# A change to a kernel

A Trainium2 kernel in Tile. Each change is traced through the code before it is run; then its result is given, and at the end why.

## The inputs

From the reference program:

~~~python
kernel_name = 'mk_adj_preln_d1_adj_256_c98efe'
def setup_inputs(seed: int = 0):
    np.random.seed(seed)
    _w = jnp.asarray
    def _rec_inputs():
        import jax
        import jax.numpy as jnp
        _gk = jax.random.key(seed)
        x = 7.22e-05 + 1 * jax.random.normal(jax.random.fold_in(_gk, 1), (32, 512, 256), jnp.float32)
        _w = (1.0 + jnp.arange(512, dtype=jnp.float32)) ** -0.5
        _w = _w / _w.mean()
        _pij = jnp.clip(0.0625 * _w[:, None] * _w[None, :], 0.0, 1.0)
        _a = jax.random.uniform(jax.random.fold_in(_gk, 2), (32, 512, 512)) < _pij
        _a = jnp.logical_or(_a, jnp.swapaxes(_a, -1, -2))
        _a = jnp.logical_or(_a, jnp.eye(512, dtype=bool))
        _af = _a.astype(jnp.float32)
        adj = _af
        return x, adj
    x, adj = _rec_inputs()
    def _L0_gnn_setup():
        import jax, jax.numpy as jnp
        import numpy as np
        from jax import lax
        DIM = 256
        EPS = 1e-05
        def _bn(h, g, b, m, v):
            scale = g / jnp.sqrt(v + EPS)
            return h * scale[None, :, None] + (b - m * scale)[None, :, None]
        def _conv1d(h, w, pad):
            return lax.conv_general_dilated(h, w, window_strides=(1,), padding=[(pad, pad)], dimension_numbers=('NCH', 'OIH', 'NCH'))
        key = jax.random.key(seed)
        ks = jax.random.split(key, 16)
        bs, n, d = (16, 2048, DIM)
        s = 0.05
        return {'x': jax.random.normal(ks[0], (bs, n, d), jnp.float32), 'mask': jnp.ones((bs, n, n), jnp.float32), 'w_se': jax.random.normal(ks[1], (3, d), jnp.float32) * s, 'b_se': jnp.zeros((3,), jnp.float32), 'conv1_w': jax.random.normal(ks[2], (d, d, 1), jnp.float32) * s, 'bn1_g': jnp.ones((d,), jnp.float32), 'bn1_b': jnp.zeros((d,), jnp.float32), 'bn1_m': jnp.zeros((d,), jnp.float32), 'bn1_v': jnp.ones((d,), jnp.float32), 'conv2_w': jax.random.normal(ks[3], (d, d, 17), jnp.float32) * s, 'bn2_g': jnp.ones((d,), jnp.float32), 'bn2_b': jnp.zeros((d,), jnp.float32), 'bn2_m': jnp.zeros((d,), jnp.float32), 'bn2_v': jnp.ones((d,), jnp.float32), 'w_msg': jax.random.normal(ks[4], (d, d), jnp.float32) * s, 'b_msg': jnp.zeros((d,), jnp.float32), 'w_ih': jax.random.normal(ks[5], (3 * d, 2 * d), jnp.float32) * s, 'b_ih': jnp.zeros((3 * d,), jnp.float32), 'w_hh': jax.random.normal(ks[6], (3 * d, d), jnp.float32) * s, 'b_hh': jnp.zeros((3 * d,), jnp.float32)}
    _L0_gnn_all = _L0_gnn_setup()
    _L0_gnn_in = {k: v for k, v in _L0_gnn_all.items() if k in ('w_se', 'b_se', 'conv1_w', 'bn1_g', 'bn1_b', 'bn1_m', 'bn1_v', 'conv2_w', 'bn2_g', 'bn2_b', 'bn2_m', 'bn2_v', 'w_msg', 'b_msg', 'w_ih', 'b_ih', 'w_hh', 'b_hh', )}
    del _L0_gnn_all
    return {
        "x": x,
        "adj": adj,
        "L0_gnn_w_se": _L0_gnn_in["w_se"],
        "L0_gnn_b_se": _L0_gnn_in["b_se"],
        "L0_gnn_conv1_w": _L0_gnn_in["conv1_w"],
        "L0_gnn_bn1_g": _L0_gnn_in["bn1_g"],
        "L0_gnn_bn1_b": _L0_gnn_in["bn1_b"],
        "L0_gnn_bn1_m": _L0_gnn_in["bn1_m"],
        "L0_gnn_bn1_v": _L0_gnn_in["bn1_v"],
        "L0_gnn_conv2_w": _L0_gnn_in["conv2_w"],
        "L0_gnn_bn2_g": _L0_gnn_in["bn2_g"],
        "L0_gnn_bn2_b": _L0_gnn_in["bn2_b"],
        "L0_gnn_bn2_m": _L0_gnn_in["bn2_m"],
        "L0_gnn_bn2_v": _L0_gnn_in["bn2_v"],
        "L0_gnn_w_msg": _L0_gnn_in["w_msg"],
        "L0_gnn_b_msg": _L0_gnn_in["b_msg"],
        "L0_gnn_w_ih": _L0_gnn_in["w_ih"],
        "L0_gnn_b_ih": _L0_gnn_in["b_ih"],
        "L0_gnn_w_hh": _L0_gnn_in["w_hh"],
        "L0_gnn_b_hh": _L0_gnn_in["b_hh"],
    }
~~~

## The kernel

This version passes the check below. Parts that the changes do not touch are left out, as marked.

~~~python
from contextlib import ExitStack
import concourse.bass as bass
import concourse.tile as tile
from concourse import mybir
from concourse.masks import make_identity
from concourse._compat import with_exitstack
F32 = mybir.dt.float32
BF16 = mybir.dt.bfloat16
AF = mybir.ActivationFunctionType
ALU = mybir.AluOpType
PSUM = bass.MemoryType.PSUM
P = 128
EPS = 1e-5
# ... lines 14 to 20 left out
_COL = {}
# ... lines 22 to 26 left out
G = 4
U = 29
Q = 18
STARTS = (0, 116, 252, 388, 523, 658, 793, 928)
# ... lines 31 to 33 left out
TURNED = 8
LEAD = 9
LONE = 6
HALF = 256
ORDER = (3, 0, 4, 2, 1)
GSCALE = (0.5, -0.5, -1.0 / 6.0, 1.0 / 6.0, 1.0)
@with_exitstack
def kernel_body(
    ctx: ExitStack,
    tc: tile.TileContext,
    x: bass.AP,
    adj: bass.AP,
    vecs: bass.AP,
    b_se: bass.AP,
    b_msg: bass.AP,
    w_se: bass.AP,
    w_msg: bass.AP,
    conv1_w: bass.AP,
    conv2_w: bass.AP,
    w_ih: bass.AP,
    w_hh: bass.AP,
    out: bass.AP,
):
    nc = tc.nc
    B, N, D = x.shape
    NT = N // P
    ND = D // P
    NH, NZ, RV = ND * UG, 2 * ND * UG, ND * (UG + 1)
    def sizes(g):
        nu = STARTS[g + 1] - STARTS[g]
        return nu, ND * nu, 2 * ND * nu, ND * (nu + 1)
    now = 0.0
    LAG = 0.17
    BUSY = 0.5
    HAND = 0.04
    MADE, BORN = {}, {}
    def region(a):
        step = a.ap[0][0]
        size = 1 + sum((c - 1) * s for s, c in a.ap[1:])
        if a.tensor.name in ON_PSUM:
            return 0, P, 0, N
        if a.tensor.name in ON_DRAM or step == 0:
            return 0, 1, a.offset, a.offset + size + step * (a.ap[0][1] - 1)
        p, f = divmod(a.offset, step)
        return p, p + a.ap[0][1], f, f + size
    def met(name, r):
        for k, end in MADE.get(name, {}).items():
            if k[0] < r[1] and r[0] < k[1] and k[2] < r[3] and r[2] < k[3]:
                yield k, end
    def released(name):
        return max([BORN.get(name, 0.0), *MADE.get(name, {}).values()])
    def done(*tiles):
        at = 0.0
        for a in tiles:
            for k, end in met(a.tensor.name, region(a)):
                if k[4]:
                    at = max(at, end + HAND)
        return at
    def after(who, outs, ins):
        at = 0.0
        for a in ins:
            for k, end in met(a.tensor.name, region(a)):
                if k[4]:
                    at = max(at, end if k[5] == who else end + HAND)
        for a in outs:
            at = max(at, BORN.get(a.tensor.name, 0.0))
            for k, end in met(a.tensor.name, region(a)):
                if k[5] != who:
                    at = max(at, end + HAND)
        return at
    def note(who, outs, ins, end):
        for a in ins:
            MADE.setdefault(a.tensor.name, {})[(*region(a), False, who)] = end
        for a in outs:
            r, known = region(a), MADE.setdefault(a.tensor.name, {})
            for k, _ in list(met(a.tensor.name, r)):
                if r[0] <= k[0] and k[1] <= r[1] and r[2] <= k[2] and k[3] <= r[3]:
                    del known[k]
            known[(*r, True, who)] = end
    class Pool:
        def __init__(self, pool, bufs, on_dram=False, on_psum=False):
# ... lines 115 to 117 left out
        def tile(self, shape, dtype, **more):
            t = self.pool.tile(shape, dtype, **more)
            self.made.append(t.tensor.name)
            BORN[t.tensor.name] = self.born
            if self.on_psum:
                ON_PSUM.add(t.tensor.name)
            if self.on_dram:
                ON_DRAM.add(t.tensor.name)
            elif "name" in more:
                ring = self.rings.setdefault(more["name"], [])
                n = more.get("bufs", self.bufs)
                if len(ring) >= n:
                    BORN[t.tensor.name] = released(ring[-n]) + HAND
                ring.append(t.tensor.name)
            return t
        def over(self):
            return max(map(released, self.made)) + HAND
        def free(self, name, bufs=None):
            ring, n = self.rings.get(name, []), bufs or self.bufs
            return released(ring[-n]) + HAND if len(ring) >= n else 0.0
    ON_DRAM, ON_PSUM = set(), set()
    def pool_of(where, name, bufs, **more):
        pool = where.enter_context(tc.tile_pool(name=name, bufs=bufs, **more))
        return Pool(pool, bufs, more.get("space") == bass.MemoryType.DRAM, more.get("space") == PSUM)
    const = pool_of(ctx, "const", 1)
    front = pool_of(ctx, "front", 2)
    cv = pool_of(ctx, "cv", 1)
    dram = pool_of(ctx, "dram", 1, space=bass.MemoryType.DRAM)
# ... lines 146 to 151 left out
    def elements(t):
        n = 1
        for k in t.shape[1:]:
# ... lines 155 to 157 left out
    class Engine:
        def __init__(self, name, engine, fixed, each, tail):
            self.name, self.engine, self.free = name, engine, 0.9
            self.fixed, self.each, self.tail = fixed, each, tail
        def dma_start(self, dst, src, **more):
            run = 4 * min(dst.ap[-1][1], src.ap[-1][1])
            name = "P" if self.name == "POOL" else "H"
            lanes = LANES.setdefault(name, [0.0] * 8)
            at = max(self.free, after("DMA", [dst], [src]), lanes[0])
            if name == "P":
                issue = (1.56 if more else 0.66) if run < 512 else 0.78 if run == 1024 else 0.55
# ... lines 169 to 172 left out
            flow = (self.free + (2.6 if name == "P" else 1.85), 4 * elements(dst) * dst.shape[0] / rate)
            FLOW.append(flow)
# ... lines 175 to 179 left out
                if (arrives, cost) == flow:
                    break
            lanes.pop(0)
            lanes.append(end)
            end += 1.0
            note("DMA", [dst], [src], end)
            self.engine.dma_start(dst, src, **more)
            return end
        def __getattr__(self, op):
# ... lines 189 to 195 stand in the diff
                if self.name == "ACT" and len(some) > 1 and some[1].tensor.name not in ON_PSUM:
                    fixed += 0.025
# ... lines 198 to 204 stand in the diff
    pool, sp = Engine("POOL", nc.gpsimd, 1.1, 0.0003, 0.0), Engine("SP", nc.sync, 0.0, 0.0, 0.0)
    narrow = False
    def on_pe(out, ins, took):
        nonlocal now
        now = max(now, after("PE", [out], ins)) + took
        more = 0.15 if took < 0.1 and elements(out) > P else 0.0
        note("PE", [out], ins, now + 0.163 + more)
    def matmul(ps, lhsT, rhs, **more):
        nonlocal narrow
        few = lhsT.shape[0] < 32
        on_pe(ps, [lhsT, rhs], (0.065 if few else max(0.2235, 0.005 + elements(ps) / 600.0)) + 0.1 * (few != narrow))
        narrow = few
        nc.tensor.matmul(ps, lhsT, rhs, **more)
# ... lines 218 to 226 left out
        nc.tensor.matmul(ps, a, identb, start=True, stop=True)
# ... lines 228 to 232 left out
    def matmul_sum(ps, pairs):
        for i, (lhsT, rhs) in enumerate(pairs):
            matmul(ps, lhsT, rhs, start=(i == 0), stop=(i == len(pairs) - 1))
# ... lines 236 to 238 left out
    def later(t, f):
        LATER.append((t, f))
        LATER.sort(key=lambda e: e[0])
    def settle():
        while LATER:
            LATER.pop(0)[1]()
    STORES = []
    def store_at(t, dst, src):
        todo = [lambda: pool.dma_start(dst, src)]
# ... lines 248 to 250 left out
        STORES.append(run)
        later(t, run)
    def settle_stores():
        while STORES:
            STORES.pop(0)()
    XS, HT, HB, HR, HR_AT, HG, XN, XR = {}, {}, {}, {}, {}, {}, {}, {}
    NORMS, NORM_AT, HTS = {}, {}, []
    scaled = set()
    HD = {b: dram.tile([P, ND, N], F32, name=f"hd{b}") for b in range(B)}
    XD_ = {b: dram.tile([N, D], F32, name=f"xd{b}") for b in range(TURNED, B)}
# ... lines 261 to 263 left out
    def fetch(b, xs=None):
        if xs is None:
            pool_ = prep if b % 2 and b < TURNED else front
            xs = pool_.tile([P, NT, D], F32, name="x_sb" if pool_ is front else "x_odd", bufs=1)
        XS[b] = xs
        step = NT // 2 if b == 0 else NT
        for c in range(0, NT, step):
# ... lines 271 to 273 left out
    def load(b, xs=None):
        if b not in XS:
            fetch(b, xs)
        NORMS[b] = norm(b)
        NORM_AT[b] = done(XS[b])
    def row_free():
        return len(HTS) < 2 or not (HTS[-2] in HR or HTS[-2] is None and turning)
# ... lines 281 to 283 left out
    def load_row(b):
        if b not in HR and row_free():
            HTS.append(b)
            settle_stores()
            HR[b] = front.tile([P, ND, N], F32, name="hT", bufs=2)
            sp.dma_start(HR[b], HD[b])
            HR_AT[b] = done(HR[b])
    def load_graph(b):
        if b < B and b not in HG and begun > b:
            settle_stores()
            HG[b] = front.tile([P, ND, N], F32, name="hTg", bufs=1)
            sp.dma_start(HG[b], HD[b])
    def load_gates(b):
        if b >= B or b in HB:
            return
        settle_stores()
        HB[b] = late.tile([P, ND, N], F32, name="hTb", bufs=2)
        sp.dma_start(HB[b], HD[b])
        HB_AT[b] = done(HB[b])
    def load_conv(b):
        if b < B and b not in XC and evacuated.get(b, 1e9) <= now:
            XC[b] = late.tile([P, ND, N], F32, name="xconv", bufs=2)
            sp.dma_start(XC[b], CD[b])
            XC_AT[b] = done(XC[b])
    def residual(b):
        if b not in XC or b in RES or now < max(XC_AT.get(b, 1e9), HB_AT.get(b, 1e9)):
            return
        dve.tensor_tensor(XC[b], XC[b], HB[b], op=ALU.add)
# ... lines 312 to 316 left out
    def load_sums(b):
        if b < B and b not in XN:
            settle_stores()
# ... lines 320 to 322 left out
            XN_AT[b] = done(XN[b])
    prep_ctx = ExitStack()
    prep = pool_of(prep_ctx, "prep", 1)
# ... lines 326 to 329 left out
    w1 = const.tile([P, ND, D], F32, name="w1")
    sp.dma_start(w1, conv1_w)
    wraw = prep.tile([P, ND, 2, 3, 3, D], F32, name="wraw")
    pool.memset(wraw[:, :, 0, 0, 0, :], 0.0)
    wflat = wraw.rearrange("p i a b c o -> p i (a b c) o")
    wmsg = const.tile([P, ND, D + 3], F32, name="wmsg")
    bmsg = const.tile([P, D + 3], F32, name="bmsg")
    ident = const.tile([P, P], F32, name="ident")
    make_identity(nc, ident)
    identb = const.tile([P, P], BF16, name="identb")
# ... lines 340 to 349 stand in the diff
        rsqrt(rs, vec[:, _COL["bn1_v"] : _COL["bn1_v"] + 2 * ND])
        return rs
    def bn_affine(rs):
        g, bb, m = (vec[:, _COL[f"bn1_{k}"] : _COL[f"bn1_{k}"] + 2 * ND] for k in "gbm")
        sc = const.tile([P, 2 * ND], F32, name="bn_scale")
        sh = const.tile([P, 2 * ND], F32, name="bn_shift")
        dve.tensor_tensor(sc, g, rs, op=ALU.mult)
        t = const.tile([P, 2 * ND], F32, name="bn_t")
        dve.tensor_tensor(t, m, sc, op=ALU.mult)
        dve.tensor_tensor(sh, bb, t, op=ALU.subtract)
# ... lines 360 to 364 left out
        at = input_of(g)
        for b in range(B + 1):
            v = U * b - STARTS[g]
            if 0 <= v <= sizes(g)[0]:
                pool.memset(at[:, : Q if v == sizes(g)[0] else LEAD, :, v : v + 1], 0.0)
                if v > 0:
                    pool.memset(at[:, Q - 1 : Q, :, v - 1 : v], 0.0)
    zeros(0)
    class Graphs:
        def __init__(self):
            self.masks, self.asked = {}, 0
            self.augr = front.tile([P, NT, 4, 32], BF16, name="augr", bufs=1)
            self.augl = front.tile([P, NT, 32], BF16, name="augl", bufs=1)
            pool.memset(self.augr, 0.0)
            pool.memset(self.augl, 0.5)
            self.left = front.tile([P, P], BF16, name="left", bufs=1)
            self.rightb = front.tile([P, N], BF16, name="rightb", bufs=1)
            self.right = front.tile([P, N], F32, name="right", bufs=1)
        def ask(self, more):
            for k in range(self.asked, min(self.asked + more, NT * B)):
                b, c = k // NT, k % NT
                m = self.masks[b, c] = front.tile([P, N], F32, name="m_sb", bufs=4)
                rows = adj[b].rearrange("(k i) m -> i k m", i=32)
                if b < TURNED:
                    sp.dma_start(m, adj[b, c * P : (c + 1) * P, :])
                for g in range(P // 32 if b >= TURNED else 0):
                    at = c * P + 32 * g
                    sp.dma_start(
                        m[32 * g : 32 * g + 32, :].rearrange("i (k j) -> i k j", j=32),
                        rows[:, :, at : at + 32],
                    )
                self.asked = k + 1
    gr = Graphs()
    def norm(b):
        xs = XS[b]
        st = front.tile([P, NT, 6], F32, name="st")
        mv = front.tile([P, NT, 2], F32, name="mv")
# ... lines 402 to 408 stand in the diff
                rsqrt(rstd[:, c + 1 - step : c + 1], mv[:, c + 1 - step : c + 1, 1])
            if c % 2:
# ... lines 411 to 422 stand in the diff
                        xs[:, c, :], xs[:, c, :], rstd[:, c : c + 1], shift[:, c : c + 1],
                        op0=ALU.mult, op1=ALU.add,
                    )
                    yield max(act.free, dve.free) + LAG
                    continue
                act.activation(
                    xs[:, c, :], xs[:, c, :], AF.Identity if b < TURNED else AF.Relu,
                    bias=shift[:, c : c + 1], scale=rstd[:, c : c + 1],
                )
                if c % 2 and c < NT - 1:
                    yield act.free + LAG if b != 1 else 0.0
    def norm_some(b):
        if now < NORM_AT[b] or b in scaled and act.free > now + BUSY:
            return False
        NORM_AT[b] = next(NORMS[b], NORM_AT[b])
        if NORMS[b].gi_frame is None:
# ... lines 439 to 441 left out
    def norm_t(b, d):
        xn = XS[b]
        if d == 0:
            settle_stores()
            HT[b] = front.tile([P, ND, N], F32, name="hT", bufs=2)
        ps = bank()
        for c in range(NT):
# ... lines 449 to 455 left out
    def conv1(g, b, o):
        hT = HT[b] if g == 0 else HR[b]
        v0, at = U * b - STARTS[g], input_of(g)
# ... lines 459 to 461 left out
        ps = bank()
# ... lines 463 to 467 left out
        parts = [
            (slice(LEAD, Q), first, full - first, Q * first),
            (slice(0, LEAD), max(first, 1), min(last + 1, U) - max(first, 1), Q * max(first, 1) - LEAD),
        ]
        for q, v, k, n in parts:
            src = bass.AP(ps.tensor, ps.offset + n - n0, [ps.ap[0], (1, LEAD), (Q, k)])
            act.activation(
                at[:, q, o, v0 + v : v0 + v + k], src, AF.Relu,
                bias=bn1_sh[:, o : o + 1], scale=bn1_sc[:, o : o + 1],
            )
        if last == U:
            act.activation(
                at[:, LEAD : LEAD + N - Q * full, o, v0 + full], ps[:, Q * full - n0 : n1 - n0],
                AF.Relu, bias=bn1_sh[:, o : o + 1], scale=bn1_sc[:, o : o + 1],
            )
    def fives(src, n, rv, new, again=None):
        flat = src.rearrange("p q e -> p (q e)")
        def get(k, some=n):
            return src[:, k : k + 3 * some - 2 : 3, :]
        def sub(dst, a, b):
            if n == 2 and a > 2:
                dve.tensor_tensor(dst, over(a), get(b) if b < 3 else over(b), op=ALU.subtract)
                return
            some = n if a < 3 else n - 1
            dve.tensor_tensor(dst[:, :some, :], get(a, some), get(b, some), op=ALU.subtract)
            if a > 2:
                at = [src[:, 3 * n - 3 + b, :], flat[:, (b - 3) * rv + 1 : (b - 2) * rv + 1]]
                dve.tensor_tensor(
                    dst[:, some, :], flat[:, (a - 3) * rv + 1 : (a - 2) * rv + 1], at[b > 2],
                    op=ALU.subtract,
                )
        def over(k):
            e = src[:, k, :]
            return bass.AP(e.tensor, e.offset, [e.ap[0], (1 - 3 * rv, 2), (1, rv)])
        def less2(dst, a, b):
            dve.scalar_tensor_tensor(dst, a, -2.0, b, op0=ALU.mult, op1=ALU.add)
        d1 = new()
        sub(d1, 3, 1)
        yield d1
        t = new()
        sub(t, 2, 0)
        yield None
        less2(t, t, d1)
        yield t
        if not again:
            t = new()
        sub(t, 4, 2)
        yield None
        less2(t, d1, t)
        yield t
        f2 = new()
        sub(f2, 3, 2)
        yield None
        t = new()
# ... lines 522 to 525 left out
        less2(f2, get(1), f2)
        yield f2
    def fives_alone(src, n, rv, t):
        flat = src.rearrange("p q e -> p (q e)")
        def each(op, ks):
            for m, some in ((slice(0, n - 1), None), (n - 1, flat)):
                def part(k):
                    if k is None:
                        return t[:, m, :]
                    if some is None or k < 3:
                        return src[:, k : k + 3 * n - 5 : 3, :] if some is None else src[:, 3 * n - 3 + k, :]
                    return flat[:, (k - 3) * rv + 1 : (k - 2) * rv + 1]
                op(t[:, m, :], *[part(k) for k in ks])
        def whole(op, ks):
            op(t, *[t if k is None else src[:, k : k + 3 * n - 2 : 3, :] for k in ks])
        def minus(a, b):
            op = lambda dst, x, y: dve.tensor_tensor(dst, x, y, op=ALU.subtract)
            (each if max(k for k in (a, b) if k is not None) > 2 else whole)(op, (a, b))
        def times(by):
            op = lambda dst, x, y: dve.scalar_tensor_tensor(dst, x, by, y, op0=ALU.mult, op1=ALU.add)
            def run(a, b):
                (each if max(k for k in (a, b) if k is not None) > 2 else whole)(op, (a, b))
# ... lines 548 to 554 left out
        ):
            for k, (op, a, b) in enumerate(steps):
                op(a, b)
                yield t if k == len(steps) - 1 else None
    def phases(name, n, rv, bufs):
        t = cv.tile([P, n * RV], F32, name=name, bufs=bufs)
        return t[:, : n * rv].rearrange("p (q e) -> p q e", e=rv)
    def x1_of(where, rv):
        t = where.tile([P, 6 * RV], F32, name="x1", bufs=1)
        return t[:, : 6 * rv].rearrange("p (q e) -> p q e", e=rv)
    def operands(g):
        rv = sizes(g)[3]
        h = h1[:, : Q * rv].rearrange("p (q e) -> p q e", q=Q)
        if g == 0:
            more = iter([cv, prep] * 2)
            firsts = fives(h, 6, rv, lambda: x1_of(next(more), rv), again=True)
        else:
            firsts = fives_alone(h, 6, rv, x1_of(cv, rv))
        for x1 in firsts:
            yield None
            if x1 is not None:
                yield from fives(x1, 2, rv, lambda: phases("x2", 2, rv, 6))
    def ends(x2, rv):
        xd = phases("xd", 2, rv, 2)
        d0 = x2[:, 0, :]
        d02 = bass.AP(d0.tensor, d0.offset, [d0.ap[0], (1, 2), (1, rv)])
        dve.tensor_tensor(
            xd, d02, x2[:, 1:2, :].to_broadcast([P, 2, rv]), op=ALU.subtract
# ... lines 583 to 602 stand in the diff
    FIRST_FAST = 0
    W_BASE, taken = [], 0
    def new_w():
        nonlocal taken
        taken += 1
        return cv.tile([P, ND, D], F32, name="w", bufs=RING)
    def store_w(dst, src):
        later(act.free + 0.3, lambda: pool.dma_start(dst, src))
    def store_sum(dst, a, b):
        def first():
            end = pool.dma_start(dst, a)
            later(end + 4.0, lambda: pool.dma_start(dst, b, accum_op=ALU.add))
# ... lines 615 to 658 stand in the diff
                WS.append(w)
                W_AT.append(act.free + LAG)
                yield 0.0
    def weights_again():
        for m in range(25, 25 * NG):
            W_BASE.append(taken)
            w = {}
            for k in (1,) if m % 25 == LONE else (2, 0, 1):
                yield
                w[k] = new_w()
                sp.dma_start(w[k], WD[m % 25][:, k])
            WS.append(w)
            W_AT.append(done(*(w.values() if isinstance(w, dict) else [w])))
    again = weights_again()
    def load_weights(done):
        while len(WS) >= 25 and taken < done + RING and next(again, 0) is None:
# ... lines 675 to 678 left out
    read = 0
    def sum_all(to=1e9):
        nonlocal summed_to
        while SUMS and summed_to < to:
            summed_to += 1
            SUMS.pop(0)[1]()
    def summed(g):
        nonlocal read
        y = None
        _, nh, nz, _ = sizes(g)
        def columns(name, **more):
            return cv.tile([P, NZ], F32, name=name, **more)[:, :nz]
        def add(dst, a, b, op=ALU.add):
            SUMS.append((sums_at, lambda: dve.tensor_tensor(dst, a, b, op=op)))
        def onto(f, z, op=ALU.add):
            SUMS.append((
                sums_at, lambda: dve.tensor_tensor(y[:, :, f], y[:, :, f], z, op=op)
            ))
        def more(dst, a, k, b, op=ALU.add):
            SUMS.append((
                sums_at, lambda: dve.scalar_tensor_tensor(dst, a, k, b, op0=ALU.mult, op1=op)
            ))
        def both(dst, ps):
            nonlocal bank_at, sums_at
            if len(ps) == 1:
                act.activation(dst, ps[0], AF.Copy)
            else:
                for k, half in enumerate(ps):
                    n = half.shape[-1]
                    act.activation(dst[:, k * n : (k + 1) * n], half, AF.Copy)
# ... lines 709 to 711 left out
        for j1 in ORDER:
# ... lines 713 to 722 left out
            add(z[:, 0, :], z[:, 0, :], n3)
            got = yield
            both(z[:, 2, :], got)
            more(z[:, 2, :], n3, 4.0, z[:, 2, :])
# ... lines 727 to 732 left out
            add(n2, n1, n2, ALU.subtract)
            more(n1, n1, 2.0, n2, ALU.subtract)
            add(zends, zends, n1[:, None, :].to_broadcast([P, 2, nz]))
            more(z[:, 1, :], n3, 2.0, n2)
            read = summed_to + len(SUMS)
            if j1 == 3:
                def first(z=z):
                    nonlocal y
                    y = cv.tile([P, 9 * NZ], F32, name="y")[:, : 9 * nz].rearrange("p (e f n) -> p e f n", e=3, f=3)
                    for f in range(3):
                        later(dve.free + 0.1, lambda f=f: act.activation(
                            y[:, :, f], z, AF.Copy, scale=float(1 << f)
                        ))
                SUMS.append((None, first))
            elif j1 in (0, 4):
                onto(j1 // 2, z)
            else:
                for f in range(3):
                    onto(f, z, ALU.subtract if (f, j1) == (1, 2) else ALU.add)
        SUMS.append((sums_at, lambda: EVAC.extend(
# ... lines 753 to 758 left out
    def evacuate():
# ... lines 760 to 763 left out
        nu, nh, _, _ = sizes(g)
# ... lines 765 to 783 left out
        act.activation(
            part.rearrange("p (u h k) -> p k h u", h=2, k=9),
            ys[:, :, :, c : c + last - first],
            AF.Identity, bias=bn2_sh[:, o : o + 1], scale=bn2_sc[:, o : o + 1],
        )
        PARTS.append(1e9)
# ... lines 790 to 808 left out
    xs = all_operands()
    def operand_some():
# ... lines 811 to 815 left out
        got = next(xs)
        if got is not None:
            X2.append(got)
            X_AT.append(dve.free + LAG)
# ... lines 820 to 823 left out
    def prepare_some():
# ... lines 825 to 827 left out
        prepare_at = next(prepare)
        return True
    def convolution():
        nonlocal at_product, cps, wide, in_product, pair
        def product(ps, *terms, clear=(True, True)):
            for o in range(ND):
                pairs = [
                    (w[k][:, i, o * P : (o + 1) * P], t[:, at + i * (nu + 1) : at + i * (nu + 1) + nu])
                    for k, t, at in terms
                    for i in range(ND)
                ]
                for n, (lhsT, rhs) in enumerate(pairs):
                    matmul(
                        ps[:, o * nu : (o + 1) * nu], lhsT, rhs,
                        start=(n == 0 and clear[o]), stop=(n == len(pairs) - 1),
                        skip_group_check=True,
                    )
        done = None
        def hand():
            nonlocal done, in_product
            in_product = False
            if done is not None:
                got, done = done, None
                sums.send(got)
        for g in range(NG):
            sums = summed(g)
            next(sums)
            nu, nh, nz, rv = sizes(g)
# ... lines 856 to 861 left out
            for n in range(25):
# ... lines 863 to 868 left out
                if late is None and len(WS) >= 25 and len(X2) >= 25 and begun >= TURNED and gathered >= DIRECT and prep.over() <= now + 1.0:
                    late_pools()
                yield lambda: len(X2) > m and len(WS) > m
                for k in (m, m + 1):
                    if 25 <= k < len(X2) and k not in XD and k % 25 != LONE:
                        XD[k] = ends(X2[k], sizes(k // 25)[3])
                        X_AT[k] = dve.free + LAG
                yield max(X_AT[m], W_AT[m], bank_at if g > 0 else 0.0)
                if exp_waits:
                    yield lambda: not exp_waits
                    yield bank_at
# ... lines 880 to 890 stand in the diff
                    if n == LONE:
                        for k in range(2):
                            product(ps[k], (1, x2[:, 1 - k, :], k), clear=(True, False))
                    else:
                        product(ps[0], (2, x2[:, 1, :], 0), clear=(True, False))
                        act.activation(ps[1], ps[0], AF.Copy)
                        yield act.free + LAG
                        load_weights(W_BASE[m] + 1)
                        for k in range(2):
                            product(ps[k], (k, XD[m][:, k, :], 0), clear=(False, False))
                        del XD[m]
                WS[m] = X2[m] = None
                done = ps if g > 0 else [ps]
                if g > 0:
                    later(now + 0.3, hand)
                at_product = m + 1
                yield now
                if g > 0:
                    yield lambda: done is None
            hand()
    def late_pools():
# ... lines 912 to 914 left out
        late.born = prep.over()
        whh = late.tile([P, ND, 3 * D], F32, name="whh")
        wih = late.tile([P, 2 * ND, 3 * D], F32, name="wih")
        sp.dma_start(whh, w_hh)
        sp.dma_start(wih, w_ih)
        wsum = late.tile([P, 3, 3, D], F32, name="wsum")
        tsum = [
            [late.tile([P, n, HALF], F32, name=f"t{k}_{j}") for j, n in enumerate((2, 1, 1))]
# ... lines 923 to 925 left out
    def weight_sums():
        for k, w in enumerate((whh, wih[:, :ND], wih[:, ND:])):
            a11, a12 = w[:, 0, :D], w[:, 1, :D]
            a21, a22 = w[:, 0, D : 2 * D], w[:, 1, D : 2 * D]
            s1, s2, s4 = (wsum[:, k, j, :] for j in range(3))
            dve.tensor_tensor(s1, a21, a22, op=ALU.add)
            dve.tensor_tensor(s2, s1, a11, op=ALU.subtract)
            dve.tensor_tensor(s4, a12, s2, op=ALU.subtract)
            dve.tensor_tensor(a21, a11, a21, op=ALU.subtract)
# ... lines 935 to 938 left out
    def data_sums(b):
        for source, steps in enumerate(((0, 1), (2,))):
            step = T_STEP.get((b, source), 0)
# ... lines 942 to 945 left out
            if sums_free[n > 1] != b or (HB_AT, RES, XN_AT)[k].get(b, 1e9) > now:
# ... lines 947 to 949 left out
            if n == 0:
                dve.tensor_tensor(
                    t13, t[:, :, HALF:], t[:, 0, :].rearrange("p (h n) -> p h n", h=2),
                    op=ALU.subtract,
                )
            elif n == 1:
                dve.tensor_tensor(t2[:, 0], t[:, 1, HALF:], t13[:, 0], op=ALU.subtract)
            else:
                dve.tensor_tensor(t4[:, 0], t[:, 1, :HALF], t2[:, 0], op=ALU.subtract)
            T_STEP[b, source] = step + 1
            if k > 0:
                T_AT[b, n, source] = dve.free + 0.3
    def messages(b, msg, c):
        ps = bank()[:, : D + 3]
        matmul_sum(ps, [(HG[b][:, i, c * P : (c + 1) * P], wmsg[:, i, :]) for i in range(ND)])
        dve.tensor_tensor(msg[:, c, : D + 3], ps, bmsg, op=ALU.add)
        if c % 2:
            m = msg[:, c - 1 : c + 1, :D]
            later(dve.free + 0.3, lambda: act.activation(m, m, AF.Relu))
    def factors(msg):
        augl, augr, v = gr.augl, gr.augr, msg[:, :, D:]
        s = v[:, :, :3]
        sq = front.tile([P, NT, 4], F32, name="sq", bufs=1)
        parts = front.tile([P, NT, 3, 4], BF16, name="parts", bufs=1)
        dve.scalar_tensor_tensor(sq[:, :, :3], s, -1.0, s, op0=ALU.mult, op1=ALU.mult)
        dve.tensor_reduce(v[:, :, 3:4], sq[:, :, :3], axis=mybir.AxisListType.X, op=ALU.add)
        dve.tensor_copy(parts[:, :, 0, :], v)
        dve.tensor_tensor(sq, v, parts[:, :, 0, :], op=ALU.subtract)
        dve.tensor_copy(parts[:, :, 1, :], sq)
        dve.tensor_tensor(parts[:, :, 2, :], sq, parts[:, :, 1, :], op=ALU.subtract)
        dve.tensor_copy(
            augl[:, :, :27].rearrange("p c (k m i) -> p c k m i", k=3, i=3),
            parts[:, :, None, :, :3].to_broadcast([P, NT, 3, 3, 3]),
        )
        dve.tensor_copy(
            augr[:, :, 0, :27].rearrange("p c (k m i) -> p c k m i", k=3, i=3),
            parts[:, :, :, None, :3].to_broadcast([P, NT, 3, 3, 3]),
        )
        dve.tensor_copy(augr[:, :, 0, 27:30], parts[:, :, :, 3])
        dve.tensor_copy(augr[:, :, 1:, :], augr[:, :, :1, :].to_broadcast([P, NT, 3, 32]))
    def factors_t():
        settle_stores()
        ps = bank()
        turn_parts(ps[:, :P], gr.augl.rearrange("p c k -> p (c k)"))
        act.activation(gr.left, ps[:, :P], AF.Copy)
        ps = bank()
        for c in range(NT):
            turn_parts(ps[:, c * P : (c + 1) * P], gr.augr[:, c].rearrange("p r k -> p (r k)"))
        act.activation(gr.rightb, ps, AF.Copy)
    def kernel_exp(at, msg):
# ... lines 1000 to 1006 left out
        for c in range(NT):
            k = slice(32 * c, 32 * c + 30)
            matmul(
                pss[c], gr.left[k, :], gr.rightb[k, :], start=True, stop=True,
                tile_position=(32 * c, 0),
            )
        for c in range(NT):
            act.activation(at[:, c, :], pss[c], AF.Exp, scale=2.0, bias=msg[:, c, D + 3 :])
    def masked(b, at, c):
        if (b, c) not in gr.masks:
            gr.ask(NT * b + c + 1 - gr.asked)
        if b < TURNED:
            m, ps = gr.masks.pop((b, c)), bank()
            for k in range(NT):
                turn(ps[:, k * P : (k + 1) * P], m[:, k * P : (k + 1) * P])
            part = at[:, :, c * P : (c + 1) * P]
            dve.tensor_tensor(part, ps.rearrange("p (k n) -> p k n", k=NT), part, op=ALU.mult)
            later(now + 1.0, lambda: gr.ask(1))
            return
        dve.transpose(gr.right, gr.masks.pop((b, c)))
        if c > 0:
            gr.ask(1)
        dve.tensor_tensor(at[:, c, :], gr.right, at[:, c, :], op=ALU.mult)
    def gather(b, msg, at, d):
        ps = bank()
        matmul_sum(ps, [(msg[:, c, d * P : (d + 1) * P], at[:, c, :]) for c in range(NT)])
        sums = gr.right if d == 0 else at[:, 0, :]
        act.activation(sums, ps, AF.Copy)
        store_at(act.free + 0.4, ND_[b, d], sums)
    XB = x.rearrange("b (k i) d -> b i k d", i=32)
    OB = out.rearrange("b (k i) d -> b i k d", i=32)
# ... lines 1038 to 1048 left out
    def begin(b):
        nonlocal begun, turning
        if b >= TURNED:
            yield lambda: b not in NORMS
            yield NORM_AT[b]
            xs = XS.pop(b)
            pool.dma_start(XD_[b].rearrange("(c p) d -> p c d", p=P), xs)
            yield done(XD_[b])
            xb = xs.rearrange("p c d -> p (c d)").rearrange("p (o n) -> p o n", o=ND)
            for o in range(ND):
                blocks(xb[:, o, :], XD_[b].rearrange("(k i) d -> i k d", i=32), o)
            yield max(done(xb), front.free("hT", 2))
            yield row_free
            HTS.append(None)
            settle_stores()
            HT[b] = front.tile([P, ND, N], F32, name="hT", bufs=2)
# ... lines 1065 to 1080 left out
        HTS.append(None)
# ... lines 1082 to 1129 left out
        at = front.tile([P, NT, N], F32, name="at", bufs=1)
# ... lines 1131 to 1152 left out
    def gates(b):
# ... lines 1154 to 1167 left out
        def products(ps, o, g, ks, then=None, of=None, clear=True):
            sources = ((whh, 0), (wih, 0), (wih, ND))
            of = of or ks
            for k in ks:
                w, at = sources[k]
                for i in range(ND):
                    matmul(
                        ps, w[:, at + i, cols(o, g)], hT[:, i, :] if k == 0 else x_in[2 * k - 2 + i],
                        start=(clear and k == of[0] and i == 0), stop=(k == of[-1] and i == ND - 1),
                        skip_group_check=True,
# ... lines 1178 to 1183 left out
        def mix_next(r, ps_n, z, o, s):
            MIXED[0] += 1
            act.activation(
                r[:, s], ps_n[:, s], AF.Tanh,
                bias=vec[:, _COL["b_ih"] + 2 * ND + o : _COL["b_ih"] + 2 * ND + o + 1],
# ... lines 1189 to 1220 left out
        def store(y, o, s):
            for g in range(P // 32):
                at = slice(32 * g, 32 * g + 32)
                dst = OB[b][:, s.start // 32 : s.stop // 32, o * P + 32 * g : o * P + 32 * g + 32]
                src = y[at, s].rearrange("i (k j) -> i k j", j=32)
# ... lines 1226 to 1254 left out
        def unit(o):
# ... lines 1256 to 1273 left out
            halves, r_made = [], []
# ... lines 1275 to 1300 left out
            if fast:
# ... lines 1302 to 1319 left out
                def given(i, g):
# ... lines 1321 to 1406 left out
                def new(k, i, end, ps_h=ps_h, o=o):
                    matmul(
                        ps_h, wih[:, k * ND + i, cols(o, 2)], x_in[2 * k + i],
                        start=False, stop=end, skip_group_check=True,
                    )
# ... lines 1412 to 1421 left out
            if not fast:
# ... lines 1423 to 1437 left out
                else:
                    parts = []
# ... lines 1440 to 1493 left out
        for n, some in sorted(first, key=lambda e: e[0]):
# ... lines 1495 to 1601 left out
    now = max(5.0, done(ident))
    keep_warm(16)
    load(0)
    while 0 in NORMS:
# ... lines 1606 to 1626 left out
        at = (b - 2) * NT * D
# ... lines 1628 to 1667 left out
_OUT = ((32, 512, 256), "float32")
# ... lines 1669 to 1673 left out
def kernel(**inputs):
# ... lines 1675 to 1679 left out
    given = {k: _np.asarray(v) for k, v in inputs.items()}
# ... lines 1681 to 1696 left out
    for name, a in sent.items():
        a = _np.ascontiguousarray(a)
        arrays[f"in_{name}_dram"] = a
        args.append(nc.dram_tensor(f"in_{name}_dram", a.shape, _mybir.dt.from_np(a.dtype), kind="ExternalInput").ap())
    shape, dtype = _OUT
    args.append(nc.dram_tensor("out_0_dram", shape, _mybir.dt.from_np(_np.dtype(dtype)), kind="ExternalOutput").ap())
# ... lines 1703 to 1706 left out
~~~

## The check

Each version is built for the chip and then run in the instruction-level simulator with its race detector on. The run must end, and the outputs must be finite and agree with the reference within bounds. A version can fail by a data race, a semaphore race, a deadlock, NaN or inf, wrong values, a read of memory that it has not written, or a refusal by the build. The simulator fills memory that was never written with NaN and refuses most reads of bytes that still belong to an earlier tile. Tile gives a tile its slot at its first write; tiles of one tag take their slots in the order in which the code first writes them, while other ready work may be reordered; a deadlock over slots is found when the kernel is built. The race detector takes semaphore waits and drains, with what follows from them, as order. Queue order serves between TensorE's matmuls and transposes, except in the row-tile case below; on another engine it does not order a compute instruction's write after an earlier compute instruction's read, whatever the distance. It also counts as data races, when nothing orders them, two engines on one PSUM bank and 32-partition quadrant, reads included; two matmuls from different row tiles of one tiling mode into one bank and quadrant; and two Pool instructions in which different Q7 cores both read or both write the same 16 partitions, the cores being counted from each operand's start partition. A wait on an engine's compute instruction covers its earlier compute instructions. Most reads of SBUF or PSUM bytes last written under another tensor's name are refused, padding included.

## Change 1, to the kernel above

~~~diff
--- before.py
+++ after.py
@@ -189,7 +189,8 @@
             def issue(*tiles, **more):
                 some = [t for t in tiles if hasattr(t, "ap")]
                 given = [v for k, v in more.items() if k in ("bias", "scale") and hasattr(v, "ap")]
-                at = max(self.free, after(self.name, some[:1], some[1:] + given))
+                outs = some[:1] + [v for k, v in more.items() if k == "accum_out"]
+                at = max(self.free, after(self.name, outs, some[1:] + given))
                 wide = some[0].ap[-1][0] > 8 and self.name == "ACT"
                 each = self.each * (1.95 if wide else 1.0)
                 fixed = 0.04 if op == "memset" else self.fixed
@@ -198,7 +199,8 @@
                 if len(some) > 1 and some[0].dtype == some[1].dtype == BF16:
                     each = 0.3 * each
                 self.free = at + fixed + each * max(elements(t) for t in some) + 0.1 * len(given)
-                note(self.name, some[:1], some[1:] + given, self.free + self.tail)
+                self.free += 0.2 * (len(outs) - 1)
+                note(self.name, outs, some[1:] + given, self.free + self.tail)
                 getattr(self.engine, op)(*tiles, **more)
             return issue
     dve, act = Engine("DVE", nc.vector, 0.066, 0.00106, 0.115), Engine("ACT", nc.scalar, 0.05, 0.00087, 0.12)
@@ -340,10 +342,13 @@
     dve.tensor_copy(identb, ident)
     mhalf = const.tile([P, 4], F32, name="mhalf")
     pool.memset(mhalf, -0.5)
-    def rsqrt(dst, var):
+    def rsqrt(dst, var, scale=None):
         n = dst.shape[-1]
         t = front.tile([P, 4], F32, name="veps")
-        dve.tensor_scalar(t[:, :n], var, EPS, None, op0=ALU.add)
+        if scale is None:
+            dve.tensor_scalar(t[:, :n], var, EPS, None, op0=ALU.add)
+        else:
+            dve.tensor_scalar(t[:, :n], var, scale, EPS, op0=ALU.mult, op1=ALU.add)
         pool.tensor_tensor(dst, t[:, :n], mhalf[:, :n], op=ALU.pow)
     def bn_scales():
         rs = const.tile([P, 2 * ND], F32, name="bn_rs")
@@ -402,7 +407,25 @@
         rstd = front.tile([P, NT], F32, name="rstd")
         shift = front.tile([P, NT], F32, name="shift")
         step = NT // 2 if b == 0 else NT
-        for c in range(NT):
+        if G <= b < TURNED:
+            sq = prep.tile([P, D], F32, name="sq_out", bufs=1)
+            less, sums = mv[:, :, 0], st[:, :, 0]
+            for c in range(NT):
+                act.activation(xs[:, c, :], xs[:, c, :], AF.Copy, accum_out=sums[:, c : c + 1])
+                yield act.free if c % 2 else 0.0
+            dve.tensor_scalar(less, sums, -1.0 / D, None, op0=ALU.mult)
+            yield dve.free + 0.2
+            for c in range(NT):
+                act.activation(
+                    sq, xs[:, c, :], AF.Square, bias=mv[:, c, 0:1], accum_out=mv[:, c, 1:2]
+                )
+                yield act.free if c % 2 else 0.0
+            rsqrt(rstd, mv[:, :, 1], 1.0 / D)
+            yield done(rstd) + 0.3
+            dve.tensor_tensor(shift, less, rstd, op=ALU.mult)
+            scaled.add(b)
+            yield dve.free + 0.2
+        for c in range(0 if G <= b < TURNED else NT):
             dve.bn_stats(st[:, c, :], xs[:, c, :])
             dve.bn_aggr(mv[:, c, :], st[:, c, :])
             if (c + 1) % step == 0:
@@ -411,12 +434,13 @@
                 yield done(rstd) + 0.3 if c == NT - 1 and b != 1 else 0.0
         for c0 in range(0, NT, step):
             k = slice(c0, c0 + step)
-            dve.scalar_tensor_tensor(
-                shift[:, k], mv[:, k, 0], -1.0, rstd[:, k], op0=ALU.mult, op1=ALU.mult
-            )
-            if b != 1:
-                scaled.add(b)
-            yield dve.free + 0.2 if b != 1 else 0.0
+            if b not in scaled:
+                dve.scalar_tensor_tensor(
+                    shift[:, k], mv[:, k, 0], -1.0, rstd[:, k], op0=ALU.mult, op1=ALU.mult
+                )
+                if b != 1:
+                    scaled.add(b)
+                yield dve.free + 0.2 if b != 1 else 0.0
             for c in range(c0, c0 + step):
                 if b == 0 and c % 2:
                     dve.tensor_scalar(
@@ -583,20 +607,28 @@
         )
         return xd
     WD = [dram.tile([P, 3, ND, D], F32, name=f"wd{n}") for n in range(25)]
-    def taps_of(get, new, inplace):
+    def taps_of(src, new, inplace, parts):
+        def get(k, s):
+            return src[:, s, k] if len(src.shape) == 4 else src[:, s, :, k]
         t = new()
-        dve.scalar_tensor_tensor(t, get(1), 2.0, get(0), op0=ALU.mult, op1=ALU.add)
-        dve.scalar_tensor_tensor(t, get(2), 4.0, t, op0=ALU.mult, op1=ALU.add)
+        for s in parts:
+            dve.scalar_tensor_tensor(t[:, s], get(1, s), 2.0, get(0, s), op0=ALU.mult, op1=ALU.add)
+            dve.scalar_tensor_tensor(t[:, s], get(2, s), 4.0, t[:, s], op0=ALU.mult, op1=ALU.add)
+            yield None
         yield t
-        yield get(0)
-        yield get(2)
+        yield get(0, slice(0, 2 * ND))
+        yield get(2, slice(0, 2 * ND))
         t = new()
-        dve.tensor_tensor(t, get(0), get(1), op=ALU.subtract)
-        dve.tensor_tensor(t, t, get(2), op=ALU.add)
+        for s in parts:
+            dve.tensor_tensor(t[:, s], get(0, s), get(1, s), op=ALU.subtract)
+            dve.tensor_tensor(t[:, s], t[:, s], get(2, s), op=ALU.add)
+            yield None
         yield t
-        s = t if inplace else new()
-        dve.scalar_tensor_tensor(s, get(1), 2.0, t, op0=ALU.mult, op1=ALU.add)
-        yield s
+        u = t if inplace else new()
+        for s in parts:
+            dve.scalar_tensor_tensor(u[:, s], get(1, s), 2.0, t[:, s], op0=ALU.mult, op1=ALU.add)
+            yield None
+        yield u
     WS, W_AT = [], []
     RING = 6
     PLAIN = 1
@@ -615,44 +647,34 @@
         later(act.free + 0.3, first)
     def weights_first():
         nonlocal copies
-        outer = [
-            taps_of(
-                lambda k, i=i: wraw[:, i, :, :, k, :],
-                lambda i=i: prep.tile([P, 2, 3, D], F32, name=f"g{i}", bufs=1),
-                True,
+        outer = taps_of(
+            wraw.rearrange("p i a b c o -> p (i a) b c o"),
+            lambda: prep.tile([P, 2 * ND, 3, D], F32, name="g", bufs=1),
+            True, (slice(0, ND), slice(ND, 2 * ND)),
+        )
+        yield done(wraw) - 2.0
+        for j1 in ORDER:
+            g = next(outer)
+            while g is None:
+                yield 0.0
+                g = next(outer)
+            inner = taps_of(
+                g, lambda: prep.tile([P, 2 * ND, D], F32, name="gg", bufs=2),
+                False, (slice(0, 2 * ND),),
             )
-            for i in range(ND)
-        ]
-        for j1 in ORDER:
-            g = []
-            for i, o in enumerate(outer):
-                if j1 == ORDER[0]:
-                    yield done(wraw) - 2.0
-                g.append(next(o))
-                yield 0.0
-            inner = [
-                taps_of(
-                    lambda k, i=i: g[i][:, :, k, :],
-                    lambda i=i: prep.tile([P, 2, D], F32, name=f"gg{i}", bufs=2),
-                    False,
-                )
-                for i in range(ND)
-            ]
             for j2 in ORDER:
-                gg = []
-                for i in range(ND):
-                    gg.append(next(inner[i]))
+                gg = next(inner)
+                while gg is None:
                     yield 0.0
+                    gg = next(inner)
                 copies = True
                 yield dve.free + 0.1
                 copies = False
                 W_BASE.append(taken)
                 w = [new_w(), new_w()]
                 for k in range(2):
-                    for i in range(ND):
-                        act.activation(
-                            w[k][:, i, :], gg[i][:, k, :], AF.Copy, scale=GSCALE[j1] * GSCALE[j2]
-                        )
+                    half = gg.rearrange("p (i a) o -> p i a o", a=2)[:, :, k, :]
+                    act.activation(w[k], half, AF.Copy, scale=GSCALE[j1] * GSCALE[j2])
                     store_w(WD[len(WS)][:, k], w[k])
                 if len(WS) != LONE:
                     store_sum(WD[len(WS)][:, 2], w[0], WD[len(WS)][:, 1])
@@ -880,11 +902,20 @@
                 w, x2 = WS[m], X2[m]
                 if g == 0:
                     ps = cps.tile([P, N], F32, name="ps_c")[:, :nz]
-                    d0, d1, d2 = (x2[:, 0, :], 0), (x2[:, 1, :], 0), (x2[:, 0, :], 1)
-                    product(ps[:, :nh], *[(0, *d0)][n == LONE :], (1, *d1))
-                    hand()
-                    yield now
-                    product(ps[:, nh:], *[(0, *d1)][n == LONE :], (1, *d2))
+                    for o in range(ND):
+                        pairs = [(k, i) for k in range(n == LONE, 2) for i in range(ND)]
+                        for k, i in pairs:
+                            t = x2[:, k, i * (nu + 1) : i * (nu + 1) + nu]
+                            matmul(
+                                bass.AP(ps.tensor, ps.offset + o * nu, [ps.ap[0], (nh, 2), (1, nu)]),
+                                w[k][:, i, o * P : (o + 1) * P],
+                                bass.AP(t.tensor, t.offset, [t.ap[0], (1 - rv if k else rv, 2), (1, nu)]),
+                                start=(k, i) == pairs[0], stop=(k, i) == pairs[-1],
+                                skip_group_check=True,
+                            )
+                        if o == 0:
+                            hand()
+                            yield now
                 else:
                     in_product = True
                     ps = [bank_[:, :nh] for bank_ in pair]
~~~

### Trace

1. The hunks in order.
   - `issue`: adds `accum_out` to the modelled outputs and 0.2 to `self.free`. This is host bookkeeping only.
   - `rsqrt`: gains `scale`, with the same tile `veps`.
   - `norm`, first part: a new ACT path for `G <= b < TURNED` (b = 4 to 7). It uses `sq_out` in `prep` plus `st`, `mv`, `rstd` and `shift`.
   - `norm`, second part: the write of `shift[:, k]` now stands under `if b not in scaled:`.
   - `taps_of` and `weights_first`: the per-`i` tiles `g0`/`g1` and `gg0`/`gg1` merge into `g` and `gg`. The two ACT copies per `k` become one.
   - `convolution`, g == 0: the two products become strided matmuls into one `ps_c` bank.

2. `issue`: `outs = some[:1] + [v for k, v in more.items() if k == "accum_out"]`. `region` takes the `[P, 1]` views through their row step, so it works on `sums[:, c : c + 1]`. Calls without `accum_out` have one output and add 0.2 * 0. The times model is unchanged for them.

3. `rsqrt` with `scale=1.0 / D`: `t = var * scale + EPS`, then `pow` with `mhalf`. The width is `n = 4`, which fits `veps` and `mhalf`, both `[P, 4]`. The call without `scale` is as before.

4. New path of `norm`, b = 4.
   - `sums` is `st[:, :, 0]` and `less` is `mv[:, :, 0]`, both `[P, 4]`.
   - Four Copies in place write `sums[:, 0]` to `sums[:, 3]`, so `less = -sum / 256` has all four inputs.
   - Four Squares read `mv[:, c, 0:1]` as bias, written just before by DVE, and put the sum of squares in `mv[:, c, 1:2]`.
   - `shift = less * rstd` equals minus the mean times rstd, which is the value that the old form gave.
   - Is `sq_out` taken from `prep` after that pool closes? `late_pools` asks for `begun >= TURNED`, and this path covers b up to 7. It costs 1 KiB.
   - The later loop `range(0 if G <= b < TURNED else NT)` makes no trips for these b, and `scaled` holds b, so the second computation of `shift` is skipped, having been done already.
   - For b = 4 to 7 every column of `shift` has a writer.

5. The same loop range for other b. `range(0 if G <= b < TURNED else NT)` parses as range(0) or range(NT), so b = 0 to 3 and b >= 8 still run `bn_stats` over four chunks. For b = 0, `step = NT // 2 = 2`, so `rsqrt` fills `rstd[:, 0:2]` after c = 1 and `rstd[:, 2:4]` after c = 3.

6. The guard on `shift`, b = 0: does each trip of `for c0 in range(0, NT, step)` still write its own columns? The trips are c0 = 0 and c0 = 2.
   - Trip c0 = 0: `scaled` starts as `set()`, so the guard is true. `shift[:, 0:2]` is written, and `if b != 1: scaled.add(b)` puts 0 into the set. Chunks 0 and 1 are then scaled.
   - Trip c0 = 2: `b not in scaled` is now false, so nothing writes `shift[:, 2:4]`. Chunk 2 reads `bias=shift[:, 2:3]` in the ACT Identity, and chunk 3 reads `shift[:, 3:4]` in the DVE `tensor_scalar`.
   - Does something remove 0 from the set between the trips? The printed uses of `scaled` are the two `add` lines, the new guard and the read in `norm_some`. The lines left out after `if NORMS[b].gi_frame is None:` stand where the generator has ended, too late for this trip.
   - `shift` is a fresh `front.tile([P, NT], F32, name="shift")`, the first of its name in the run, with no memset. Columns 2 and 3 have no writer under that name.

7. Is this path run on every schedule? `load(0)` sets `NORMS[0] = norm(0)`, and `while 0 in NORMS:` follows at the start of the kernel. The trip is fixed by Python at build time, so no ordering of ready work supplies the missing write. For b = 1 to 3 and b >= 8, `step = NT` gives one trip and the guard does no harm; b = 1 never enters the set, but it has one trip as well.

8. `taps_of`, remaining places.
   - `wraw.rearrange("p i a b c o -> p (i a) b c o")` merges strides 18D and 9D, which is one run.
   - `src[:, s, :, k]` equals the old `wraw[:, i, :, :, k, :]` for s = 0:2 and 2:4.
   - The values still come in the sequence 3, 0, 4, 2, 1, with `None` between parts.
   - `g` (bufs=1) is rewritten at j1 = 2, after all inner readers of the first `g` have been emitted. `gg` (bufs=2) holds t and u together, the most that are alive.
   - The total bytes equal those of the former pairs. `half` picks a = k for both i, matching the `[P, ND, D]` of `w[k]`.

9. The strided matmuls, nu = 116, nh = 232, rv = 234.
   - Outputs for o = 1 are columns 116 to 231 and 348 to 463, inside one 512-column bank.
   - For k = 0 the step `rv` goes from `x2[:, 0]` to `x2[:, 1]`. For k = 1 the step 1 - 234 = -233 goes from `x2[:, 1]` to `x2[:, 0]` shifted by one. These are d0, d1 and d1, d2 as before. With i = 1 the last element is 118 + 115 = 233, in bounds.
   - The o = 1 start clears the bank's bits only after the o = 0 group has stopped. By the Trainium skill's PSUM page `first_mm` clears bits and not data, so the o = 0 sums stay.
   - At n = 6 the pairs hold only k = 1, as before.

10. Weighing. Steps 2 to 4, 8 and 9 close. Step 6 leaves two reads, in the first batch and on every schedule, of `shift` columns that no instruction writes. The simulator holds NaN there, so a later symptom would be NaN in `x_sb`; the fault met first is the read of unwritten memory itself. The forecast is a failure by such a read, with NaN as the nearest alternative label.

Verdict before the run: it reads memory that it has not written, or goes out of bounds (chance of passing: 3 in 100).

### Result

The version read memory that it had not written, or went out of bounds.

~~~text
RuntimeError: Attempt to read data for sbuf tensor shift_316 (id: 25) accessed memory that's uninitialized
~~~

## Trying a fix

Step 6 found it: `shift_316` is the `shift` tile of `norm(0)`, and its columns 2 and 3 lack a writer. `scaled` records a batch, not a trip. The guard must exempt only the batches whose new path fills all of `shift`, so it needs that path's own condition.

~~~diff
--- before.py
+++ after.py
@@ -435,5 +435,5 @@
         for c0 in range(0, NT, step):
             k = slice(c0, c0 + step)
-            if b not in scaled:
+            if not G <= b < TURNED:
                 dve.scalar_tensor_tensor(
                     shift[:, k], mv[:, k, 0], -1.0, rstd[:, k], op0=ALU.mult, op1=ALU.mult
~~~

For b = 0 both trips now write their own two columns before chunks 0 to 3 read them, and adding 0 to the set twice changes nothing. Batches 4 to 7 still skip the write, as their ACT path has filled all four columns. No tile is added. The restored yield in the second trip stood there before the change. What remains is a fault further on, hidden by this early stop: the strided matmuls or the merged weight tiles. Chance of passing: 86 in 100.

The patched version passed the check.

The patched version passed; it was not run on a chip. The run confirms that with both halves of `shift` written the whole kernel passes, and the merged taps, the strided matmuls and the ACT path pass with it, though no run tested any of them alone. The patch cures the fault: it restores the missing write, adds no wait beyond it, and gives up no part of the change, since batches 4 to 7 still skip the second computation. The printed code shows no other place to mend.

## Why change 1 failed

The deciding rule, that a read of unwritten memory is refused, comes from the check's text. Before the change these lines were protected because `shift[:, k]` was written unconditionally on each trip of `for c0 in range(0, NT, step)`. The message names no instruction, so whether chunk 2's ACT read or chunk 3's DVE read came first is not shown. A chip would be harmed as well: by the code, half of the first batch's rows would be shifted by whatever bytes those columns held (not run).

The trace in hindsight. The forecast was right. Step 6 decided it by running both trips for `b == 0`, and step 7 made it certain on every schedule. Step 6 closed the left-out lines of `norm_some` by their position, and the runs are consistent with that. Step 4's answer on `prep` rests partly on left-out lines. The first result settled the `shift` doubt, but that version stopped early; the patched version keeps the other hunks and passed, which bears out the closings of steps 2 to 4, 8 and 9 as far as this check reaches.

To carry over. When a write inside a loop is put under a flag that the same loop body sets, run the second trip by hand for every case with more than one trip, and list which slices each trip was to write.
